# A change to a kernel

A Trainium2 kernel in raw Bass. Each change is traced through the code before it is run; then its result is given, and at the end why.

## The inputs

From the reference program:

~~~python
kernel_name = 'mk_flamingo_gated_d1_seqx_r4_c8a348'
~~~

The reference program's inputs, by name, type and shape:

~~~text
x: float32 [4, 512, 256]
ctx_1024: float32 [4, 512, 256]
g_xattn: float32 [1]
g_ffn: float32 [1]
L0_xattn_wq: float32 [1024, 256]
L0_xattn_wk: float32 [1024, 256]
L0_xattn_wv: float32 [1024, 256]
L0_xattn_wo: float32 [256, 1024]
L0_ffn_shared_up: float32 [2, 128, 256]
L0_ffn_shared_down: float32 [2, 256, 128]
L0_ffn_routed_up: float32 [16, 128, 256]
L0_ffn_routed_down: float32 [16, 256, 128]
L0_ffn_router_w: float32 [16, 256]
~~~

## The kernel

This version passes the check below. Parts that the changes do not touch are left out, as marked.

~~~python
from contextlib import ExitStack
import numpy as np
from concourse import mybir
F32 = mybir.dt.float32
F32R = mybir.dt.float32r
ALU = mybir.AluOpType
ACT = mybir.ActivationFunctionType
AX_X = mybir.AxisListType.X
P = 128
B, L, D = 4, 512, 256
H, DH, W = 16, 64, 64
QUAD = 32
ROPE_BASE = 10000.0
KC = D // P
TT = L // P
G = 4
GD = G * DH
GROUPS = H // G
UNITS = B * GROUPS
CHUNKS = UNITS * G
NS, NR, TOPK = 2, 16, 4
NE = NS + NR
SENT = 8 - TOPK
EPS = 1e-5
SCALE = float(DH) ** -0.5
MASKED = -1e30
PIECE = KC * D
WPIECES = 4 * GROUPS
RAW = 4
WARM_UP = 3
BUFS = 4
ORDER = [("k", 0), ("v", 0), ("q", 0), ("k", 1), ("q", 1), ("v", 1), ("q", 2), ("k", 2), ("v", 2), ("y", 0),
         ("q", 3), ("k", 3), ("v", 3), ("y", 1), ("y", 2), ("y", 3)]
PIECE_OF = {name: i for i, name in enumerate(ORDER)}
LO_ON_V = (0, 1, 2, 4, 6, 7, 8, 10, 12, 14, 16, 18, 20)
OPENED = 5
CLOSING = 61
WEIGHT_STEPS = {5: 9, 6: 10, 7: 11, 8: 12, 9: 13, 11: 14, 13: 15, 41: 16, 45: 17, 49: 18, 51: 19, 53: 20, 55: 21}
PRELOADED = 4
def products(stationary, moving):
    (sh, sl), (mh, ml) = stationary, moving
    return ((sh, mh), (sh, ml), (sl, mh))
def build(nc, x_d, ctx_d, gx_d, gf_d, w_d, e_d, rw_d, cos_d, sin_d, mask_d, ident_d, out_d):
    with ExitStack() as ctx:
        def sb(name, shape, dt=F32):
            return ctx.enter_context(nc.sbuf_tensor(name, shape, dt))
        def sem(name):
            return ctx.enter_context(nc.semaphore(name))
# ... lines 49 to 52 left out
        xTh = [sb(f"xTh{i}", [P, KC, L], F32R) for i in range(2)]
        xTl = [sb(f"xTl{i}", [P, KC, L], F32R) for i in range(2)]
        craw = sb("craw", [P, KC, L])
        cos = sb("cos", [P, L])
        sin = sb("sin", [P, L])
# ... lines 58 to 82 left out
        gate_bc = arena[:, 0:NR * L].rearrange("p (e n) -> p e n", e=NR)
# ... lines 84 to 92 left out
        act_g = sneg_a[:, :, :, :].rearrange("p a t c -> p a (t c)")
        act_f = prob[:, :, :, :].rearrange("p a t c -> p a (t c)")
# ... lines 95 to 104 left out
        gT = craw[0:QUAD, 0, :]
        logits = craw[:, 1, 0:TT * QUAD].rearrange("p (t e) -> p t e", t=TT)
        gate = craw[:, 1, TT * QUAD:2 * TT * QUAD].rearrange("p (t e) -> p t e", t=TT)
        gT_d = nc.dram_tensor("gate_scratch", (B, NR, L), F32).ap()
        ring = [ctx.enter_context(nc.psum_tensor(f"ring{i}", [P, 2, L], F32)) for i in range(2)]
        psS = [ctx.enter_context(nc.psum_tensor(f"psS{i}", [P, TT, P], F32)) for i in range(2)]
        psT = ctx.enter_context(nc.psum_tensor("psT", [P, TT, P], F32))
        psO = ctx.enter_context(nc.psum_tensor("psO", [P, L], F32))
        in_x = [sem(f"in_x{b}") for b in range(B)]
        in_x0 = [sem(f"in_x0_{half}") for half in range(2)]
        in_ctx = sem("in_ctx")
        in_ctx0 = [sem(f"in_ctx0_{kc}") for kc in range(KC)]
        in_raw = [sem(f"in_raw{i}") for i in range(RAW)]
        in_ident, in_rope = sem("in_ident"), sem("in_rope")
        in_const = sem("in_const")
        idle_set = sem("idle_set")
        pool_init = sem("pool_init")
# ... lines 122 to 125 left out
        c_hi, c_lo = sem("c_hi"), sem("c_lo")
# ... lines 127 to 129 left out
        ln_norm = sem("ln_norm")
        xT_pe, xT_hi, xT_lo = sem("xT_pe"), sem("xT_hi"), sem("xT_lo")
# ... lines 132 to 139 left out
        p_pe, p_out = sem("p_pe"), sem("p_out")
        oT_pe, oT_hi, oT_lo = sem("oT_pe"), sem("oT_hi"), sem("oT_lo")
        y_pe, y_out = sem("y_pe"), sem("y_out")
        dve_link, pool_link = sem("dve_link"), sem("pool_link")
        r_pe, r_sub, r_exp = sem("r_pe"), sem("r_sub"), sem("r_exp")
        gT_out, gT_dram = sem("gT_out"), sem("gT_dram")
        xn_turned, x1_turned = sem("xn_turned"), sem("x1_turned")
        gate_in = [sem(f"gate_in{i}") for i in range(NR)]
        up_pe, f_gelu, f_mul = sem("up_pe"), sem("f_gelu"), sem("f_mul")
        f_hi, f_lo, down_pe = sem("f_hi"), sem("f_lo"), sem("down_pe")
        z_out, out_done = sem("z_out"), sem("out_done")
        def slot(i):
            return i if i < NE else i - NE
        def expert_piece(e):
            return WPIECES + e
# ... lines 155 to 185 left out
        experts = [(b, e) for b in range(B) for e in range(NE)]
        N = len(experts)
        after = {n: [] for n in range(N + 2)}
        for e in range(NS + PRELOADED, NE):
            after[e - PRELOADED].append(("w", expert_piece(e)))
        for b in range(B - 1):
            for e, kind in ((3, "stat"), (4, "norm_a"), (4, "norm_b")):
                after[b * NE + e].append((kind, B + b + 1))
            for quarter in range(4):
                after[b * NE + 5 + quarter].append(("turn", 4 * (b + 1) + quarter))
            for e, kind in ((9, "xhi"), (10, "xlo"), (11, "r"), (12, "rexp"), (13, "pick_a"), (14, "pick_b"),
                            (15, "gT")):
                after[b * NE + e].append((kind, b + 1))
            after[b * NE + 15] += [("spread", 4 * (b + 1) + quarter) for quarter in range(4)]
        for b in range(B):
            for quarter, e in enumerate((9, 12, 16, 17)):
                after[b * NE + e].append(("back", 4 * b + quarter))
            after[b * NE + NE + 1].append(("z", b))
        in_ring = ("xT", "q", "k", "v", "y", "r")
# ... lines 205 to 210 left out
        def banks(job):
            if job in ring_at:
                r = ring[ring_at[job] % 2]
                return [r[:, 0, :], r[:, 1, :]]
            return [psT[:, :, :].rearrange("p t c -> p (t c)"),
                    psO[:, :]]
        def both_banks(job):
            return ring[ring_at[job] % 2]
        def rotated(kind, u, pair=1):
            if kind == "k":
                return 2 * u + pair + 1
            return pair + 1 if u == 0 else u + 2
        def joined(kind, u, pair=1):
            return 2 * u + pair + 1 if kind == "k" or u < 2 else u + 3
        def rotations(kind, u):
            if kind == "k" or u == 0:
                return [(rotated(kind, u, pair), slice(pair, pair + 1)) for pair in range(2)]
            return [(rotated(kind, u), slice(0, 2))]
        def released(job):
            kind, n = job
            return {"xT": (xT_lo, n + 1), "q": (qk_mul[0], rotated("q", n)), "k": (qk_mul[1], rotated("k", n)),
                    "v": (v_out, n + 1), "y": (y_out, n + 1),
                    "r": (r_sub, n + 1)}[kind]
        def fillings(u):
            return u // 2 + 1
        def side(j):
            return 0 if j < B else (j - B) % 2
        def wait_w_lo(eng, i):
            on_v = sum(n <= i for n in LO_ON_V)
            if i in LO_ON_V:
                eng.wait_ge(w_lo_v, on_v)
            else:
                eng.wait_ge(w_lo_p, i + 1 - on_v)
        def wait_slot_free(eng, i):
            if i >= NE:
                kind, g = ORDER[slot(i)]
                eng.wait_ge(y_pe if kind == "y" else v_pe, (B - 1) * GROUPS + g + 1)
        def gated_parts(n):
            if n < NS:
                return xTh[1][:, n, :], xTl[1][:, n, :]
            return oTh[:, n % 2, :], oTl[:, n % 2, :]
        def sums(b, kc):
            if b % 2:
                return ring[1][:, kc, :]
            return psS[kc][:, :, :].rearrange("p t c -> p (t c)")
        def z_of(b):
            return x[:, b, :, :].rearrange("p t d -> p (t d)").rearrange("p (k n) -> p k n", k=KC)
# ... lines 258 to 260 left out
        def _(sp):
            def load_piece(i):
                if i >= RAW:
                    sp.wait_ge(w_hi, i - RAW + 1)
                    wait_w_lo(sp, i - RAW)
                src = w_d[i] if i < WPIECES else e_d[i - WPIECES]
                sp.dma_start(raw[:, i % RAW, :], src).then_inc(in_raw[i % RAW], 16)
            def load_ctx(b):
                sp.wait_ge(c_lo, b + 1)
                sp.dma_start(craw[:, :, :], ctx_d[b]).then_inc(in_ctx, 16)
            def shift_values(u):
                sp.wait_ge(v_out, u + 1)
                sp.dma_start(v_sh[W:P, u % 2, :, :], v_al[0:W, u % 2, :, :]).then_inc(v_in[u % 2], 16)
                sp.dma_start(v_sh[0:W, u % 2, 1:TT, :],
                             v_al[W:P, u % 2, 0:TT - 1, :]).then_inc(v_in[u % 2], 16)
            def spread_gates(n):
                b, quarter = divmod(n, 4)
                if quarter == 0:
                    sp.wait_ge(gT_out, b + 1)
                    sp.dma_start(gT_d[b], gT[0:NR, :]).then_inc(gT_dram, 16)
                    sp.wait_ge(gT_dram, 16 * (b + 1))
                for r in range(quarter * NR // 4, (quarter + 1) * NR // 4):
                    if b:
                        sp.wait_ge(f_mul, (b - 1) * NR + r + 1)
                    elif r == 0:
                        sp.wait_ge(qk_rot[0], joined("q", UNITS - 1))
                        sp.wait_ge(qk_rot[1], joined("k", UNITS - 1))
                    elif r == 4:
                        sp.wait_ge(s_pe, CHUNKS)
                        sp.wait_ge(s_exp, CHUNKS)
                    sp.dma_start(gate_bc[:, r, :],
                                 gT_d[b, r].partition_broadcast(P)).then_inc(gate_in[r], 16)
            load_piece(0)
            for kc in range(KC):
                sp.dma_start(craw[:, kc, :], ctx_d[0][:, kc, :]).then_inc(in_ctx0[kc], 16)
            for half in range(2):
                part = slice(2 * half, 2 * half + 2)
                sp.dma_start(x[:, 0, part, :], x_d[0][:, part, :]).then_inc(in_x0[half], 16)
            load_piece(1)
            sp.dma_start(ident[:, :], ident_d).then_inc(in_ident, 16)
            load_piece(2)
            sp.dma_start(cos[:, :], cos_d).then_inc(in_rope, 16)
            sp.dma_start(sin[:, :], sin_d).then_inc(in_rope, 16)
            load_piece(3)
            for dst, src in ((mask[:, :, :], mask_d), (rw[:, :, :], rw_d),
                             (gates_in[:, 0:1], gx_d.partition_broadcast(P)),
                             (gates_in[:, 1:2], gf_d.partition_broadcast(P))):
                sp.dma_start(dst, src).then_inc(in_const, 16)
            def store(b):
                for i in range(4):
                    part = slice(i % 2 * (L // 2), (i % 2 + 1) * (L // 2))
                    sp.wait_ge(z_out, 4 * b + i + 1)
                    sp.dma_start(out_d[b][:, i // 2, part], z_of(b)[:, i // 2, part]).then_inc(out_done, 16)
            def do(job):
                kind, n = job
                if kind == "w" and n + RAW < WPIECES + NE:
                    load_piece(n + RAW)
                elif kind == "q" and n % GROUPS == 0 and n // GROUPS + 1 < B:
                    b = n // GROUPS + 1
                    sp.dma_start(x[:, b, :, :], x_d[b]).then_inc(in_x[b], 16)
                    load_ctx(b)
                elif kind == "v":
                    shift_values(n)
                elif kind == "spread":
                    spread_gates(n)
                elif kind == "z":
                    store(n)
# ... lines 328 to 340 left out
        def _(pool):
            links = [0]
            def link(ins):
                links[0] += 1
                ins.then_inc(pool_link, 1)
                pool.wait_ge(pool_link, links[0])
# ... lines 347 to 352 left out
            def rotate_q(n):
                part = swap[:, 0, :, :]
                pool.wait_ge(qk_swap[0], rotated("q", n))
                link(pool.tensor_tensor(part, part, sin[:, :].unsqueeze(1).to_broadcast(part.shape),
                                        ALU.mult))
                pool.wait_ge(qk_mul[0], rotated("q", n))
                pool.tensor_tensor(qT[:, n % 2, :, :], qT[:, n % 2, :, :], part,
                                   ALU.add).then_inc(qk_rot[0], 1)
            def rotate_pair(i, n, pair):
                part = swap[:, i, pair, :]
                dst = (qT, kT)[i][:, n % 2, pair, W * i:W * i + L]
                pool.wait_ge(qk_swap[i], rotated("qk"[i], n, pair))
                link(pool.tensor_tensor(part, part, sin[:, :], ALU.mult))
                pool.wait_ge(qk_mul[i], rotated("qk"[i], n, pair))
                pool.tensor_tensor(dst, dst, part, ALU.add).then_inc(qk_rot[i], 1)
            def divide(c):
                pool.wait_ge(s_inv, c + 1)
                pool.tensor_tensor(prob[:, c % BUFS, :, :], prob[:, c % BUFS, :, :],
                                   rinv[:, c % BUFS, :].unsqueeze(2).to_broadcast([P, TT, P]),
                                   ALU.mult).then_inc(s_norm, 1)
            def do(job):
                kind, n = job
                if kind == "w" and n not in LO_ON_V:
                    pool.wait_ge(w_hi, n + 1)
                    pool.tensor_tensor(wl[:, slot(n), :], raw[:, n % RAW, :],
                                       wh[:, slot(n), :].bitcast(F32),
                                       ALU.subtract).then_inc(w_lo_p, 1)
                elif kind == "ctx":
                    pool.wait_ge(c_hi, n + 2)
                    pool.tensor_tensor(xTl[1][:, :, :], craw[:, :, :], xTh[1][:, :, :].bitcast(F32),
                                       ALU.subtract).then_inc(c_lo, 1)
                elif kind == "stat":
                    pool.wait_ge(ln_stat, n + 1)
                    if n:
                        pool.wait_ge(ln_norm, n)
                    power = pool.tensor_tensor(rstd[:, :], vare[:, :], mhalf[:, :], ALU.pow)
                    if n == 0:
                        power.then_inc(ln_rstd, 1)
                        return
                    link(power)
                    pool.tensor_tensor(shift[:, :], nmean[:, :], rstd[:, :], ALU.mult).then_inc(ln_rstd, 1)
            do(("stat", 0))
            pool.wait_ge(ln_norm, 1)
            do(("w", 3))
            pool.wait_ge(in_rope, 32)
            rotate_pair(1, 0, 0)
            rotate_pair(1, 0, 1)
            rotate_pair(0, 0, 0)
            rotate_pair(0, 0, 1)
# ... lines 402 to 427 left out
        def _(act):
            def round_bank_pair(dst, job, ready, done):
                act.wait_ge(ready, job[1] + 1)
                two = banks(job)
                if job in ring_at:
                    act.activation(dst[:, :, :], both_banks(job)[:, :, :], ACT.Copy).then_inc(done, 1)
                else:
                    act.activation(dst[:, 0, :], two[0], ACT.Copy)
                    act.activation(dst[:, 1, :], two[1], ACT.Copy).then_inc(done, 1)
            def gelu(n):
                act.wait_ge(up_pe, n + 1)
                if n >= 2:
                    act.wait_ge(f_lo, n - 1)
                act.activation(act_g[:, n % 2, :], ring[0][:, n % 2, :],
                               ACT.Gelu).then_inc(f_gelu, 1)
            def round_gated(n):
                b, e = experts[n]
                if e < NS:
                    act.wait_ge(f_gelu, n + 1)
                else:
                    act.wait_ge(f_mul, b * NR + e - NS + 1)
                if n < NS:
                    act.wait_ge(v_pe, UNITS)
                elif n < NS + 2:
                    act.wait_ge(y_pe, UNITS)
                else:
                    act.wait_ge(down_pe, KC * (n - 1))
                src = act_g if e < NS else act_f
                act.activation(gated_parts(n)[0], src[:, n % 2, :], ACT.Copy).then_inc(f_hi, 1)
            def expert(n):
                if 1 <= n <= N:
                    round_gated(n - 1)
                if n < N:
                    gelu(n)
            def do(job):
                kind, n = job
                if kind == "w":
                    act.wait_ge(in_raw[n % RAW], 16 * (n // RAW + 1))
                    wait_slot_free(act, n)
                    act.activation(wh[:, slot(n), :], raw[:, n % RAW, :], ACT.Copy).then_inc(w_hi, 1)
                elif kind == "ctx" and n == 0:
                    for kc in range(KC):
                        act.wait_ge(in_ctx0[kc], 16)
                        act.activation(xTh[1][:, kc, :], craw[:, kc, :], ACT.Copy).then_inc(c_hi, 1)
                elif kind == "ctx":
                    act.wait_ge(in_ctx, 16 * n)
                    act.wait_ge(v_pe, GROUPS * n)
                    act.activation(xTh[1][:, :, :], craw[:, :, :], ACT.Copy).then_inc(c_hi, 1)
                elif kind == "xT":
                    round_bank_pair(xTh[side(n)], job, xT_pe, xT_hi)
                elif kind == "v":
                    act.wait_ge(v_pe, n + 1)
                    if n >= 2:
                        act.wait_ge(oT_pe, 2 * (n - 1))
                        act.wait_ge(v_in[n % 2], 32 * (fillings(n) - 1))
                    act.activation(v_al[:, n % 2, :, :].rearrange("p t d -> p (t d)"),
                                   both_banks(job)[:, :, :].rearrange("p a n -> p (a n)"),
                                   ACT.Copy).then_inc(v_out, 1)
                elif kind == "expert":
                    expert(n)
                elif kind == "rexp":
                    act.wait_ge(r_sub, n + 1)
                    act.activation(lexp[:, :, :], lex[:, :, :], ACT.Exp).then_inc(r_exp, 1)
                elif kind == "xhi":
                    X = side(B + n)
                    act.wait_ge(xn_turned, 4 * n)
                    if n == 1:
                        act.wait_ge(down_pe, KC * NS)
                    else:
                        act.wait_ge(up_pe, NE * (n - 1))
                        act.wait_ge(r_pe, n - 1)
                    act.activation(xTh[X][:, :, :], xnT, ACT.Copy).then_inc(xT_hi, 1)
                elif kind in ("norm_a", "norm_b"):
                    normalise(n, kind)
            def normalise(j, kind):
                act.wait_ge(ln_rstd, j + 1)
                act.wait_ge(xT_pe, min(j, B + 1))
                if j > B + 1:
                    act.wait_ge(xn_turned, 4 * (j - B - 1))
                for t in range(TT // 2) if kind == "norm_a" else range(TT // 2, TT):
                    last = act.activation(xn[:, t, :], x[:, j % B, t, :], ACT.Identity,
                                          bias=shift[:, t:t + 1], scale=rstd[:, t:t + 1])
                if kind == "norm_b":
                    last.then_inc(ln_norm, 1)
            def softmax_numerator(c):
                act.wait_ge(s_max, c + 1)
                if c >= BUFS:
                    act.wait_ge(p_pe, c - BUFS + 1)
                for t in range(TT):
                    last = act.activation(prob[:, c % BUFS, t, :], sneg[c % BUFS][:, t, :], ACT.Exp,
                                          bias=nmax[:, c % 4, t:t + 1], scale=-1.0,
                                          accum_out=rsum[:, c % 4, t:t + 1])
                last.then_inc(s_exp, 1)
            def copy_transposed(c):
                act.wait_ge(p_pe, c + 1)
                if c >= 4:
                    act.wait_ge(oT_pe, c // 2 - 1)
                act.activation(pT[:, c % 4, :, :], psT[:, :, :], ACT.Copy).then_inc(p_out, 1)
            def round_att(p):
                act.wait_ge(oT_pe, p + 1)
                if p >= 2:
                    act.wait_ge(y_pe, p // 2)
                act.activation(oTh[:, p % 2, :], psO[:, :], ACT.Copy).then_inc(oT_hi, 1)
            for job in (("w", 0), ("ctx", 0), ("w", 1), ("w", 2), ("w", 3), ("xT", 0), ("w", 4), ("w", 5),
                        ("v", 0), ("w", 6)):
                do(job)
            act.wait_ge(in_const, consts)
            act.activation(tg[:, :], gates_in[:, :], ACT.Tanh).then_inc(tg_done, 1)
            act.activation(rw_parts[:, :, 0, :], rw[:, :, :], ACT.Copy).then_inc(rw_hi, 1)
            softmax_numerator(0)
            softmax_numerator(1)
# ... lines 539 to 584 left out
        def _(dve):
            links = [0]
            def link(ins):
                links[0] += 1
                ins.then_inc(dve_link, 1)
                dve.wait_ge(dve_link, links[0])
            def rest_bank_pair(dst, hi, job, hi_done, done):
                dve.wait_ge(hi_done, job[1] + 1)
                two = banks(job)
                if job in ring_at:
                    dve.tensor_tensor(dst[:, :, :], both_banks(job)[:, :, :], hi[:, :, :].bitcast(F32),
                                      ALU.subtract).then_inc(done, 1)
                else:
                    dve.tensor_tensor(dst[:, 0, :], two[0], hi[:, 0, :].bitcast(F32), ALU.subtract)
                    dve.tensor_tensor(dst[:, 1, :], two[1], hi[:, 1, :].bitcast(F32),
                                      ALU.subtract).then_inc(done, 1)
            def statistics(j):
                b = j % B
                if 1 <= j < B:
                    dve.wait_ge(in_x[b], 16)
                elif j:
                    dve.wait_ge(y_out, GROUPS * (b + 1))
                for t in range(TT):
                    if j == 0 and t % 2 == 0:
                        dve.wait_ge(in_x0[t // 2], 16)
                    last = dve.bn_stats(stats[:, t, :], x[:, b, t, :])
                link(last)
                for t in range(TT):
                    last = dve.bn_aggr(mv[:, t, :], stats[:, t, :])
                link(last)
                if j:
                    dve.tensor_scalar(nmean[:, :], mv[:, :, 0], -1.0, None, ALU.mult)
                dve.tensor_scalar(vare[:, :], mv[:, :, 1], EPS, None, ALU.add).then_inc(ln_stat, 1)
            def normalise_first():
                dve.wait_ge(ln_rstd, 1)
                for t in range(TT):
                    last = dve.tensor_scalar(xn[:, t, :], x[:, 0, t, :], mv[:, t, 0:1],
                                             rstd[:, t:t + 1], ALU.subtract, ALU.mult)
                last.then_inc(ln_norm, 1)
            def rotate(job, pair=None):
                kind, u = job
                i = "qk".index(kind)
                if u == 0:
                    dve.wait_ge(in_rope, 32)
                else:
                    dve.wait_ge(qk_rot[i], joined(kind, u - 1))
                if u >= 2:
                    dve.wait_ge(s_pe, G * (u - 1))
                dst = qT[:, u % 2, :, :] if kind == "q" else kT[:, u % 2, :, W:]
                for done, pairs in rotations(kind, u):
                    if pair is not None and pair != pairs.start:
                        continue
                    part = both_banks(job)[:, pairs, :]
                    dve.wait_ge(qk_pe[i], rotated("q", u, pairs.start) if u == 0 else u + 2)
                    dve.stream_shuffle(swap[:, i, pairs, :], part,
                                       [(lane + QUAD // 2) % QUAD for lane in range(QUAD)]
                                       ).then_inc(qk_swap[i], 1)
                    dve.tensor_tensor(dst[:, pairs, :], part,
                                      cos[:, :].unsqueeze(1).to_broadcast(part.shape),
                                      ALU.mult).then_inc(qk_mul[i], 1)
            def turn(dst, src, a):
                blocks = src[QUAD * a:QUAD * (a + 1), :, :].rearrange("p t (k c j) -> p t k c j", k=KC, c=4)
                for c in range(4):
                    to = dst[QUAD * c:QUAD * (c + 1), :, :].rearrange("p k (t a j) -> p t k a j", t=TT, a=4)
                    last = dve.transpose(to[:, :, :, a, :], blocks[:, :, :, c, :])
                return last
            def router(b):
                dve.wait_ge(r_pe, b + 1)
                if b == 0:
                    dve.wait_ge(c_lo, KC + B - 1)
                    dve.memset(gate[:, :, :], 0.0)
                by_tokens = banks(("r", b))[0][0:QUAD, :].rearrange("p (t a j) -> p t a j", t=TT, a=4)
                for a in range(4):
                    last = dve.transpose(logits[QUAD * a:QUAD * (a + 1), :, :], by_tokens[:, :, a, :])
                link(last)
                link(dve.tensor_tensor(lex[:, :, :], logits[:, :, 0:NR], logits[:, :, NR:], ALU.add))
                link(dve.tensor_reduce(lmax[:, :], lex[:, :, :], AX_X, ALU.max))
                dve.tensor_tensor(lex[:, :, :], lex[:, :, :],
                                  lmax[:, :].unsqueeze(2).to_broadcast([P, TT, NR]),
                                  ALU.subtract).then_inc(r_sub, 1)
            def pick_a(b):
                dve.wait_ge(r_exp, b + 1)
                link(dve.tensor_reduce(lsum[:, :], lexp[:, :, :], AX_X, ALU.add))
                link(dve.reciprocal(linv[:, :], lsum[:, :]))
                if b == 0:
                    dve.wait_ge(pool_init, 1)
                link(dve.tensor_tensor(pr[:, :, 0:NR], lexp[:, :, :],
                                       linv[:, :].unsqueeze(2).to_broadcast([P, TT, NR]), ALU.mult))
                for t in range(TT):
                    last = dve.max(top[:, t, :], pr[:, t, 0:NR])
                link(last)
            def pick_b(b):
                link(dve.memset(top[:, :, TOPK:8], -1.0))
                for t in range(TT):
                    last = dve.match_replace(rep[:, t, :], top[:, t, :], pr[:, t, :], -2.0)
                link(last)
                link(dve.scalar_tensor_tensor(gate[:, :, 0:NR], rep[:, :, 0:NR], -1.5, pr[:, :, 0:NR],
                                              ALU.is_lt, ALU.mult))
            def gated(n):
                b, e = experts[n]
                r = e - NS
                dve.wait_ge(f_gelu, n + 1)
                dve.wait_ge(gate_in[r], 16 * (b + 1))
                if b == 0 and r == 0:
                    dve.wait_ge(p_pe, CHUNKS)
                dve.wait_ge(f_hi, n - 1)
                dve.tensor_tensor(act_f[:, n % 2, :], act_g[:, n % 2, :], gate_bc[:, r, :],
                                  ALU.mult).then_inc(f_mul, 1)
            def rest_gated(n):
                b, e = experts[n]
                dve.wait_ge(f_hi, n + 1)
                hi, lo = gated_parts(n)
                src = act_g if e < NS else act_f
                dve.tensor_tensor(lo, src[:, n % 2, :], hi.bitcast(F32),
                                  ALU.subtract).then_inc(f_lo, 1)
            def expert(n):
                if 1 <= n <= N:
                    rest_gated(n - 1)
                if n < N and experts[n][1] >= NS:
                    gated(n)
            def do(job):
# ... lines 706 to 708 left out
                    dve.tensor_tensor(wl[:, slot(n), :], raw[:, n % RAW, :],
                                      wh[:, slot(n), :].bitcast(F32), ALU.subtract
                                      ).then_inc(w_lo_v, 1)
                elif kind == "ctx" and n == 0:
                    for kc in range(KC):
                        dve.wait_ge(c_hi, kc + 1)
                        dve.tensor_tensor(xTl[1][:, kc, :], craw[:, kc, :], xTh[1][:, kc, :].bitcast(F32),
                                          ALU.subtract).then_inc(c_lo, 1)
                elif kind == "stat":
                    statistics(n)
                elif (kind, n) == ("norm", 0):
                    normalise_first()
                elif kind == "xT":
                    rest_bank_pair(xTl[side(n)], xTh[side(n)], job, xT_hi, xT_lo)
                elif kind in "qk":
# ... lines 724 to 748 left out
                elif kind == "turn":
                    b, a = divmod(n, 4)
                    dve.wait_ge(ln_norm, B + b + 1)
                    if b == 1:
                        dve.wait_ge(oT_pe, CHUNKS // 2)
                    turn(xnT, xn, a).then_inc(xn_turned, 1)
                elif kind == "xlo":
                    X = side(B + n)
                    dve.wait_ge(xT_hi, B + n + 1)
                    dve.tensor_tensor(xTl[X][:, :, :], xnT, xTh[X][:, :, :].bitcast(F32),
                                      ALU.subtract).then_inc(xT_lo, 1)
                elif kind == "back":
                    b, a = divmod(n, 4)
                    dve.wait_ge(y_out, GROUPS * (b + 1))
                    if b == 0:
                        dve.wait_ge(oT_pe, CHUNKS // 2)
                    turn(x1T, x[:, b, :, :], a).then_inc(x1_turned, 1)
                elif kind == "expert":
                    expert(n)
                elif kind == "z":
                    dve.wait_ge(x1_turned, 4 * (n + 1))
                    for i in range(4):
                        kc, part = i // 2, slice(i % 2 * (L // 2), (i % 2 + 1) * (L // 2))
                        dve.wait_ge(down_pe, KC * (NE * (n + 1) - 1) + kc + 1)
                        dve.scalar_tensor_tensor(z_of(n)[:, kc, part], sums(n, kc)[:, part],
                                                 tg[:, 1:2], x1T[:, kc, part],
                                                 ALU.mult, ALU.add).then_inc(z_out, 1)
            def score_max(c):
                dve.wait_ge(s_pe, c + 1)
                if c == 0:
                    dve.wait_ge(in_const, consts)
                if c >= BUFS:
                    dve.wait_ge(s_exp, c - BUFS + 1)
                for t in range(TT):
                    last = dve.tensor_tensor_reduce(sneg[c % BUFS][:, t, :], psS[c % 2][:, t, :],
                                                    mask[:, min(t, 1), :], -SCALE, -MASKED * 1e3,
                                                    ALU.add, ALU.min, nmax[:, c % 4, t:t + 1])
                last.then_inc(s_max, 1)
            def invert(c):
                dve.wait_ge(s_exp, c + 1)
                if c >= BUFS:
                    dve.wait_ge(s_norm, c - BUFS + 1)
                dve.reciprocal(rinv[:, c % BUFS, :], rsum[:, c % BUFS, :]).then_inc(s_inv, 1)
            def rest_att(p):
                dve.wait_ge(oT_hi, p + 1)
                dve.tensor_tensor(oTl[:, p % 2, :], psO[:, :], oTh[:, p % 2, :].bitcast(F32),
                                  ALU.subtract).then_inc(oT_lo, 1)
            for job in (("w", 0), ("ctx", 0), ("stat", 0), ("w", 1), ("w", 2), ("norm", 0)):
                do(job)
            rotate(("k", 0), 0)
            do(("xT", 0))
            rotate(("k", 0), 1)
            do(("w", 4))
            rotate(("q", 0))
            rotate(("k", 1), 0)
# ... lines 804 to 820 left out
            for c, jobs in steps:
                if c == G + 3:
                    dve.wait_ge(rw_hi, 1)
                    dve.tensor_tensor(rw_parts[:, :, 1, :], rw[:, :, :],
                                      rw_parts[:, :, 0, :].bitcast(F32), ALU.subtract).then_inc(rw_lo, 1)
                if c % 2 == 0:
                    score_max(c)
                    score_max(c + 1)
                invert(c - 1)
                if c in attended:
                    rest_att(attended[c])
                for job in jobs:
                    do(job)
            invert(60)
            router(0)
            score_max(62)
            invert(61)
            rest_att(29)
            score_max(63)
            pick_a(0)
# ... lines 841 to 861 left out
        def _(pe):
            def product(out, stationary, moving, start=True, stop=True, check=False):
                n = len(stationary)
                for i, (s, m) in enumerate(zip(stationary, moving)):
                    for j, (a, b) in enumerate(products(s, m)):
                        last = pe.matmul(out, a, b, start=start and i == 0 and j == 0,
                                         stop=stop and i == n - 1 and j == 2,
                                         skip_group_check=check)
                return last
            def weights(i):
                pe.wait_ge(w_hi, i + 1)
                wait_w_lo(pe, i)
            def cols(i, a, n):
                return wh[:, slot(i), a:a + n], wl[:, slot(i), a:a + n]
            def keep_warm(count):
                bank = psS[0][:, :, :].rearrange("p t c -> p (t c)")
                for _ in range(count):
                    pe.matmul(bank, idle[:, 0:P], idle[:, :],
                              start=True, stop=True)
            def claim(job):
                if job == last_y:
                    pe.wait_ge(*released(ring_jobs[-1]))
                elif job in ring_at:
                    at = ring_jobs.index(job)
                    if at >= 2:
                        pe.wait_ge(*released(ring_jobs[at - 2]))
                elif job[0] == "r":
                    pe.wait_ge(p_out, CHUNKS)
                    pe.wait_ge(r_sub, job[1])
            def up(n):
                b, e = experts[n]
                i = expert_piece(e)
                if b == 0:
                    weights(i)
                if n < 2:
                    pe.wait_ge(*released(("r", 0)))
                else:
                    pe.wait_ge(f_gelu, n - 1)
                if e == 0:
                    pe.wait_ge(xT_lo, B + b + 1)
                X = side(B + b)
                product(ring[0][:, n % 2, :], [cols(i, kc * P, P) for kc in range(KC)],
                        [(xTh[X][:, kc, :], xTl[X][:, kc, :]) for kc in range(KC)]
                        ).then_inc(up_pe, 1)
            def down(n):
                b, e = experts[n]
# ... lines 908 to 919 left out
            def expert(n):
                if n < N - 1:
                    up(n)
                if n == N - 2:
                    up(n + 1)
                if n >= 4:
                    down(n - 2)
            def do(job):
# ... lines 928 to 941 left out
                elif kind in "qk":
# ... lines 943 to 949 left out
                    X = 0 if kind == "q" else 1
# ... lines 951 to 980 left out
                elif kind == "r":
                    pe.wait_ge(rw_lo, 1)
                    pe.wait_ge(xT_lo, B + n + 1)
                    X = side(B + n)
# ... lines 985 to 990 left out
            def scores(c):
                u, h = divmod(c, G)
                pe.wait_ge(qk_rot[0], joined("q", u, h // 2))
                pe.wait_ge(qk_rot[1], joined("k", u, h // 2))
                if c:
                    pe.wait_ge(s_max, c)
                for blk in range(L // W):
                    t, e = divmod(blk, 2)
                    for odd in range(2):
                        rows = slice(odd * DH, odd * DH + DH)
                        last = pe.matmul(psS[odd][e * W:(e + 1) * W, t, :],
                                         qT[rows, u % 2, h // 2, blk * W:(blk + 1) * W],
                                         kT[rows, u % 2, h // 2, blk * W:(blk + 2) * W],
                                         start=True, stop=True)
                        if blk == L // W - 1:
                            last.then_inc(s_pe, 1)
            def transpose_probs(c):
                pe.wait_ge(s_norm, c + 1)
                if c:
                    pe.wait_ge(p_out, c)
                for t in range(TT):
                    last = pe.transpose(psT[:, t, :], prob[:, c % BUFS, t, :], ident[:, :])
                last.then_inc(p_pe, 1)
            def values(p):
                u, pair = divmod(p, 2)
                pe.wait_ge(p_out, 2 * p + 2)
                if pair == 0:
                    pe.wait_ge(v_out, u + 1)
                    pe.wait_ge(v_in[u % 2], 32 * fillings(u))
                if p:
                    pe.wait_ge(oT_lo, p)
                else:
                    pe.wait_ge(pool_init, 1)
                for blk in range(L // W):
                    t, e = divmod(blk, 2)
                    v = v_al if e else v_sh
                    for h in range(2):
                        head = 2 * pair + h
                        last = pe.matmul(psO[h * DH:(h + 1) * DH, blk * W:(blk + 1) * W],
                                         v[:, u % 2, t, head * DH:(head + 1) * DH],
                                         pT[:, (2 * p + h) % 4, t, e * W:(e + 1) * W],
                                         start=True, stop=True)
                last.then_inc(oT_pe, 1)
            pe.wait_ge(idle_set, 1)
            keep_warm(WARM_UP)
            do(("k", 0))
            do(("v", 0))
            do(("xT", 0))
            keep_warm(1)
            do(("q", 0))
            do(("k", 1))
            scores(0)
# ... lines 1043 to 1084 left out
_OUT = ((B, L, D), "float32")
# ... lines 1086 to 1090 left out
    cos = np.ascontiguousarray(np.cos(ang).astype(np.float32))
    sin = np.sin(ang).astype(np.float32) * np.where(row % QUAD < QUAD // 2, -1, 1).astype(np.float32)[:, None]
# ... lines 1093 to 1097 left out
    return cos, np.ascontiguousarray(sin), mask, np.eye(P, dtype=np.float32)
def kernel(x, ctx_1024, g_xattn, g_ffn, L0_xattn_wq, L0_xattn_wk, L0_xattn_wv, L0_xattn_wo,
# ... lines 1100 to 1103 left out
    def a(v):
        return np.asarray(v)
# ... lines 1106 to 1119 left out
    cos, sin, mask, ident = tables()
# ... lines 1121 to 1124 left out
    args = [nc.dram_tensor(k, v.shape, F32, kind="ExternalInput").ap() for k, v in arrays.items()]
    args.append(nc.dram_tensor("out", (B, P, KC, L), F32, kind="ExternalOutput").ap())
# ... lines 1127 to 1130 left out
~~~

## The check

Each version is built for the chip and then run in the instruction-level simulator with its race detector on. The run must end, and the outputs must be finite and agree with the reference within bounds. A version can fail by a data race, a semaphore race, a deadlock, NaN or inf, wrong values, a read of memory that it has not written, or a refusal by the build. The simulator fills memory that was never written with NaN and refuses most reads of bytes that still belong to an earlier tile.

## Change 1, to the kernel above

~~~diff
--- before.py
+++ after.py
@@ -27,12 +27,12 @@
 PIECE = KC * D
 WPIECES = 4 * GROUPS
 RAW = 4
-WARM_UP = 3
+WARM_UP = 5
 BUFS = 4
 ORDER = [("k", 0), ("v", 0), ("q", 0), ("k", 1), ("q", 1), ("v", 1), ("q", 2), ("k", 2), ("v", 2), ("y", 0),
          ("q", 3), ("k", 3), ("v", 3), ("y", 1), ("y", 2), ("y", 3)]
 PIECE_OF = {name: i for i, name in enumerate(ORDER)}
-LO_ON_V = (0, 1, 2, 4, 6, 7, 8, 10, 12, 14, 16, 18, 20)
+LO_ON_V = (0, 2, 4, 6, 7, 8, 10, 12, 14, 16, 18, 20)
 OPENED = 5
 CLOSING = 61
 WEIGHT_STEPS = {5: 9, 6: 10, 7: 11, 8: 12, 9: 13, 11: 14, 13: 15, 41: 16, 45: 17, 49: 18, 51: 19, 53: 20, 55: 21}
@@ -115,7 +115,7 @@
         in_ctx = sem("in_ctx")
         in_ctx0 = [sem(f"in_ctx0_{kc}") for kc in range(KC)]
         in_raw = [sem(f"in_raw{i}") for i in range(RAW)]
-        in_ident, in_rope = sem("in_ident"), sem("in_rope")
+        in_ident, in_cos, in_sin = sem("in_ident"), sem("in_cos"), sem("in_sin")
         in_const = sem("in_const")
         idle_set = sem("idle_set")
         pool_init = sem("pool_init")
@@ -191,14 +191,18 @@
         for b in range(B - 1):
             for e, kind in ((3, "stat"), (4, "norm_a"), (4, "norm_b")):
                 after[b * NE + e].append((kind, B + b + 1))
-            for quarter in range(4):
-                after[b * NE + 5 + quarter].append(("turn", 4 * (b + 1) + quarter))
-            for e, kind in ((9, "xhi"), (10, "xlo"), (11, "r"), (12, "rexp"), (13, "pick_a"), (14, "pick_b"),
-                            (15, "gT")):
+            if b == 0:
+                after[7].append(("xT", B + 1))
+            else:
+                for quarter in range(4):
+                    after[b * NE + 5 + quarter].append(("turn", 4 * (b + 1) + quarter))
+                after[b * NE + 9].append(("xhi", b + 1))
+                after[b * NE + 10].append(("xlo", b + 1))
+            for e, kind in ((11, "r"), (12, "rexp"), (13, "pick_a"), (14, "pick_b"), (15, "gT")):
                 after[b * NE + e].append((kind, b + 1))
             after[b * NE + 15] += [("spread", 4 * (b + 1) + quarter) for quarter in range(4)]
-        for b in range(B):
-            for quarter, e in enumerate((9, 12, 16, 17)):
+        for b, slots in enumerate(((9, 11, 16, 17), (2, 11, 16, 17), (2, 11, 16, 17), (3, 5, 7, 9))):
+            for quarter, e in enumerate(slots):
                 after[b * NE + e].append(("back", 4 * b + quarter))
             after[b * NE + NE + 1].append(("z", b))
         in_ring = ("xT", "q", "k", "v", "y", "r")
@@ -290,17 +294,17 @@
                         sp.wait_ge(s_exp, CHUNKS)
                     sp.dma_start(gate_bc[:, r, :],
                                  gT_d[b, r].partition_broadcast(P)).then_inc(gate_in[r], 16)
+            for half in range(2):
+                part = slice(2 * half, 2 * half + 2)
+                sp.dma_start(x[:, 0, part, :], x_d[0][:, part, :]).then_inc(in_x0[half], 16)
             load_piece(0)
             for kc in range(KC):
                 sp.dma_start(craw[:, kc, :], ctx_d[0][:, kc, :]).then_inc(in_ctx0[kc], 16)
-            for half in range(2):
-                part = slice(2 * half, 2 * half + 2)
-                sp.dma_start(x[:, 0, part, :], x_d[0][:, part, :]).then_inc(in_x0[half], 16)
             load_piece(1)
+            sp.dma_start(cos[:, :], cos_d).then_inc(in_cos, 16)
             sp.dma_start(ident[:, :], ident_d).then_inc(in_ident, 16)
+            sp.dma_start(sin[:, :], sin_d).then_inc(in_sin, 16)
             load_piece(2)
-            sp.dma_start(cos[:, :], cos_d).then_inc(in_rope, 16)
-            sp.dma_start(sin[:, :], sin_d).then_inc(in_rope, 16)
             load_piece(3)
             for dst, src in ((mask[:, :, :], mask_d), (rw[:, :, :], rw_d),
                              (gates_in[:, 0:1], gx_d.partition_broadcast(P)),
@@ -392,10 +396,10 @@
                     link(power)
                     pool.tensor_tensor(shift[:, :], nmean[:, :], rstd[:, :], ALU.mult).then_inc(ln_rstd, 1)
             do(("stat", 0))
-            pool.wait_ge(ln_norm, 1)
+            do(("w", 1))
+            pool.wait_ge(in_sin, 16)
+            rotate_pair(1, 0, 0)
             do(("w", 3))
-            pool.wait_ge(in_rope, 32)
-            rotate_pair(1, 0, 0)
             rotate_pair(1, 0, 1)
             rotate_pair(0, 0, 0)
             rotate_pair(0, 0, 1)
@@ -436,8 +440,11 @@
                     act.activation(dst[:, 1, :], two[1], ACT.Copy).then_inc(done, 1)
             def gelu(n):
                 act.wait_ge(up_pe, n + 1)
-                if n >= 2:
+                if n >= 2 and experts[n - 2][1] < NS:
                     act.wait_ge(f_lo, n - 1)
+                elif n >= 2:
+                    b, e = experts[n - 2]
+                    act.wait_ge(f_mul, b * NR + e - NS + 1)
                 act.activation(act_g[:, n % 2, :], ring[0][:, n % 2, :],
                                ACT.Gelu).then_inc(f_gelu, 1)
             def round_gated(n):
@@ -452,8 +459,8 @@
                     act.wait_ge(y_pe, UNITS)
                 else:
                     act.wait_ge(down_pe, KC * (n - 1))
-                src = act_g if e < NS else act_f
-                act.activation(gated_parts(n)[0], src[:, n % 2, :], ACT.Copy).then_inc(f_hi, 1)
+                src = act_g[:, n % 2, :] if e < NS else act_f[:, n % 4, :]
+                act.activation(gated_parts(n)[0], src, ACT.Copy).then_inc(f_hi, 1)
             def expert(n):
                 if 1 <= n <= N:
                     round_gated(n - 1)
@@ -490,20 +497,17 @@
                     act.activation(lexp[:, :, :], lex[:, :, :], ACT.Exp).then_inc(r_exp, 1)
                 elif kind == "xhi":
                     X = side(B + n)
-                    act.wait_ge(xn_turned, 4 * n)
-                    if n == 1:
-                        act.wait_ge(down_pe, KC * NS)
-                    else:
-                        act.wait_ge(up_pe, NE * (n - 1))
-                        act.wait_ge(r_pe, n - 1)
+                    act.wait_ge(xn_turned, 4 * (n - 1))
+                    act.wait_ge(up_pe, NE * (n - 1))
+                    act.wait_ge(r_pe, n - 1)
                     act.activation(xTh[X][:, :, :], xnT, ACT.Copy).then_inc(xT_hi, 1)
                 elif kind in ("norm_a", "norm_b"):
                     normalise(n, kind)
             def normalise(j, kind):
                 act.wait_ge(ln_rstd, j + 1)
-                act.wait_ge(xT_pe, min(j, B + 1))
-                if j > B + 1:
-                    act.wait_ge(xn_turned, 4 * (j - B - 1))
+                act.wait_ge(xT_pe, min(j, B + 2))
+                if j > B + 2:
+                    act.wait_ge(xn_turned, 4 * (j - B - 2))
                 for t in range(TT // 2) if kind == "norm_a" else range(TT // 2, TT):
                     last = act.activation(xn[:, t, :], x[:, j % B, t, :], ACT.Identity,
                                           bias=shift[:, t:t + 1], scale=rstd[:, t:t + 1])
@@ -528,7 +532,7 @@
                 if p >= 2:
                     act.wait_ge(y_pe, p // 2)
                 act.activation(oTh[:, p % 2, :], psO[:, :], ACT.Copy).then_inc(oT_hi, 1)
-            for job in (("w", 0), ("ctx", 0), ("w", 1), ("w", 2), ("w", 3), ("xT", 0), ("w", 4), ("w", 5),
+            for job in (("w", 0), ("ctx", 0), ("w", 1), ("xT", 0), ("w", 2), ("w", 3), ("w", 4), ("w", 5),
                         ("v", 0), ("w", 6)):
                 do(job)
             act.wait_ge(in_const, consts)
@@ -615,17 +619,22 @@
                 if j:
                     dve.tensor_scalar(nmean[:, :], mv[:, :, 0], -1.0, None, ALU.mult)
                 dve.tensor_scalar(vare[:, :], mv[:, :, 1], EPS, None, ALU.add).then_inc(ln_stat, 1)
-            def normalise_first():
+            def normalise_first(half):
                 dve.wait_ge(ln_rstd, 1)
-                for t in range(TT):
+                for t in range(2 * half, 2 * half + 2):
                     last = dve.tensor_scalar(xn[:, t, :], x[:, 0, t, :], mv[:, t, 0:1],
                                              rstd[:, t:t + 1], ALU.subtract, ALU.mult)
-                last.then_inc(ln_norm, 1)
+                if half:
+                    last.then_inc(ln_norm, 1)
+            def rest_ctx(kc):
+                dve.wait_ge(c_hi, kc + 1)
+                dve.tensor_tensor(xTl[1][:, kc, :], craw[:, kc, :], xTh[1][:, kc, :].bitcast(F32),
+                                  ALU.subtract).then_inc(c_lo, 1)
             def rotate(job, pair=None):
                 kind, u = job
                 i = "qk".index(kind)
                 if u == 0:
-                    dve.wait_ge(in_rope, 32)
+                    dve.wait_ge(in_cos, 16)
                 else:
                     dve.wait_ge(qk_rot[i], joined(kind, u - 1))
                 if u >= 2:
@@ -687,15 +696,14 @@
                 dve.wait_ge(gate_in[r], 16 * (b + 1))
                 if b == 0 and r == 0:
                     dve.wait_ge(p_pe, CHUNKS)
-                dve.wait_ge(f_hi, n - 1)
-                dve.tensor_tensor(act_f[:, n % 2, :], act_g[:, n % 2, :], gate_bc[:, r, :],
+                dve.tensor_tensor(act_f[:, n % 4, :], act_g[:, n % 2, :], gate_bc[:, r, :],
                                   ALU.mult).then_inc(f_mul, 1)
             def rest_gated(n):
                 b, e = experts[n]
                 dve.wait_ge(f_hi, n + 1)
                 hi, lo = gated_parts(n)
-                src = act_g if e < NS else act_f
-                dve.tensor_tensor(lo, src[:, n % 2, :], hi.bitcast(F32),
+                src = act_g[:, n % 2, :] if e < NS else act_f[:, n % 4, :]
+                dve.tensor_tensor(lo, src, hi.bitcast(F32),
                                   ALU.subtract).then_inc(f_lo, 1)
             def expert(n):
                 if 1 <= n <= N:
@@ -709,15 +717,8 @@
                     dve.tensor_tensor(wl[:, slot(n), :], raw[:, n % RAW, :],
                                       wh[:, slot(n), :].bitcast(F32), ALU.subtract
                                       ).then_inc(w_lo_v, 1)
-                elif kind == "ctx" and n == 0:
-                    for kc in range(KC):
-                        dve.wait_ge(c_hi, kc + 1)
-                        dve.tensor_tensor(xTl[1][:, kc, :], craw[:, kc, :], xTh[1][:, kc, :].bitcast(F32),
-                                          ALU.subtract).then_inc(c_lo, 1)
                 elif kind == "stat":
                     statistics(n)
-                elif (kind, n) == ("norm", 0):
-                    normalise_first()
                 elif kind == "xT":
                     rest_bank_pair(xTl[side(n)], xTh[side(n)], job, xT_hi, xT_lo)
                 elif kind in "qk":
@@ -749,8 +750,6 @@
                 elif kind == "turn":
                     b, a = divmod(n, 4)
                     dve.wait_ge(ln_norm, B + b + 1)
-                    if b == 1:
-                        dve.wait_ge(oT_pe, CHUNKS // 2)
                     turn(xnT, xn, a).then_inc(xn_turned, 1)
                 elif kind == "xlo":
                     X = side(B + n)
@@ -793,11 +792,16 @@
                 dve.wait_ge(oT_hi, p + 1)
                 dve.tensor_tensor(oTl[:, p % 2, :], psO[:, :], oTh[:, p % 2, :].bitcast(F32),
                                   ALU.subtract).then_inc(oT_lo, 1)
-            for job in (("w", 0), ("ctx", 0), ("stat", 0), ("w", 1), ("w", 2), ("norm", 0)):
-                do(job)
+            do(("stat", 0))
+            do(("w", 0))
+            rest_ctx(0)
+            normalise_first(0)
+            rest_ctx(1)
+            normalise_first(1)
             rotate(("k", 0), 0)
+            rotate(("k", 0), 1)
             do(("xT", 0))
-            rotate(("k", 0), 1)
+            do(("w", 2))
             do(("w", 4))
             rotate(("q", 0))
             rotate(("k", 1), 0)
@@ -826,15 +830,18 @@
                 if c % 2 == 0:
                     score_max(c)
                     score_max(c + 1)
-                invert(c - 1)
+                if c < CLOSING - 1:
+                    invert(c - 1)
                 if c in attended:
                     rest_att(attended[c])
                 for job in jobs:
+                    if (c, job[0]) == (CLOSING - 2, "xT"):
+                        invert(CLOSING - 2)
                     do(job)
             invert(60)
             router(0)
+            invert(61)
             score_max(62)
-            invert(61)
             rest_att(29)
             score_max(63)
             pick_a(0)
@@ -885,8 +892,11 @@
                     at = ring_jobs.index(job)
                     if at >= 2:
                         pe.wait_ge(*released(ring_jobs[at - 2]))
+                elif job[0] == "xT":
+                    pe.wait_ge(p_out, CHUNKS)
+                    pe.wait_ge(oT_lo, CHUNKS // 2)
                 elif job[0] == "r":
-                    pe.wait_ge(p_out, CHUNKS)
+                    pe.wait_ge(xT_lo, B + 2)
                     pe.wait_ge(r_sub, job[1])
             def up(n):
                 b, e = experts[n]
@@ -1034,9 +1044,8 @@
             pe.wait_ge(idle_set, 1)
             keep_warm(WARM_UP)
             do(("k", 0))
+            do(("xT", 0))
             do(("v", 0))
-            do(("xT", 0))
-            keep_warm(1)
             do(("q", 0))
             do(("k", 1))
             scores(0)
~~~

### Trace

1. Inventory, in diff order.
- `WARM_UP` 3→5: more matmuls on `psS[0]`. `LO_ON_V` drops 1.
- `in_rope` becomes `in_cos` and `in_sin`.
- Schedule: b=0 replaces turn/xhi/xlo by `("xT", B+1)` in `after[7]`; `back` slots move.
- SP loads: x first, cos before ident, sin before piece 2.
- Pool opening: `w 1` in, `ln_norm` wait out, `w 3` between rotations.
- ACT: `gelu` wait, `act_f` slot n%4, `xhi` and `normalise` waits, `xT 0` before `w 2`.
- DVE: split normalise and `rest_ctx`; `gated` loses its `f_hi` wait; `turn` loses its `oT_pe` wait; opening reordered; `invert` 59 and 61 move.
- PE: `claim` gains an xT branch, the r branch changes; `xT 0` precedes `v 0`; one `keep_warm` goes.

2. Weight remainders. The DVE now runs w 0, 2, 4; Pool runs 1, 3. For i=1, `on_v`=1 and the wait is `w_lo_p >= 1`. For i=3, `on_v`=2 and it is `w_lo_p >= 2`. For i=4, `w_lo_v >= 3`. At i=22, `on_v`=12, giving `w_lo_p >= 11`, one above the old count, matching the extra Pool piece. Counts agree.

3. Opening loads. `load_piece(0..3)` has no wait, so SP is never blocked there. The first half of x signals `in_x0[0]`, the second `in_x0[1]`; `statistics(0)` waits for each. cos is read only by DVE `rotate`, which waits `in_cos`; sin only by Pool, which waits `in_sin` before its first rotation. Each new semaphore receives one DMA of 16.

4. Can the opening lock?
- ACT: w 0, ctx halves, w 1, then `xT 0`, which needs `xT_pe >= 1`.
- PE: k 0 (w 0 and ctx remainders from the DVE), then xT 0, which needs xn, written by `normalise_first` before any DVE rotation.
- DVE: stat 0, w 0, both ctx remainders and both normalise halves, then both halves of k 0, then xT 0. Nothing there needs PE beyond k 0 and xT 0.
- - Pool: w 1 needs `w_hi >= 2`, which ACT gives before xT 0. w 3 needs `w_hi >= 4`, after ACT's xT 0, itself independent of Pool's w 1 and w 3.
- v 0 needs piece 1 (Pool); q 0 needs piece 2, made by DVE `do(("w", 2))` before `rotate(("q", 0))`.
The printed waits close without a cycle, claims aside.

5. The removed Pool `ln_norm >= 1` wait. Does `rstd` lose protection? `stat` with n=1 still does `pool.wait_ge(ln_norm, n)` before overwriting `rstd`. `w 1` writes a distinct `wl` slot. Closed.

6. Which banks does xT 0 use? In the passing order PE ran k 0, v 0, xT 0, while the DVE ran k 0 pair 1 after xT 0. Had xT 0 held a ring place, one of the three jobs would wait for a release that comes too late. So xT 0 uses the `psT`/`psO` arm. The new `elif job[0] == "xT"` in `claim` waits `p_out >= 64` and `oT_lo >= 32`. If `do(("xT", 0))` calls `claim`, PE stops for ever. The call site in PE's `do` is left out, so the printed lines do not decide this. A guard there for n=0 would make the branch serve only xT 5.

7. xT 5. PE reaches it after expert 7. Norm 5 runs at 4 and brings `ln_norm` to 6. Output goes to `psT` and `psO`: last readers are `copy_transposed(63)` (`p_out` 64) and `rest_att(31)` (`oT_lo` 32), both awaited by the new claim. ACT writes `xTh[1]`, since side(5)=1. The old wait was `down_pe >= 4`, because experts 0 and 1 keep gated parts there. By expert 7 PE has issued `down(5)`; where `down(0)` and `down(1)` are issued is left out, but they belong ahead of `down(2)`. The Trainium skill's TensorE page states that matmuls start and complete in program order, so `xT_pe >= 6` covers them. `xTl[1]` is written after `xT_hi`.

8. r 1 reuses `psT`: `xT_lo >= 6` means ACT and DVE have finished reading both banks. `up` for b=1 waits the same value. Layout: `turn` places token t·128+a·32+j and feature k·128+32c+lane, the plain transposed layout that the PE path already gives for b=0. Values agree.

9. Counts after that. The first `turn` is now for b=2, so `xn_turned` is 4 when `xhi` n=2 waits 4·(2−1)=4. `xhi` n=2 writes `xTh[0]` after `up_pe >= 18` and `r_pe >= 1`; n=3 waits 36 and 2. `xT_hi` is 6 after xT 5 and 7 after xhi 2, equal to `B + n + 1`. Normalise j=6 waits `xT_pe >= 6`; j=7 waits `xn_turned >= 4`. All match. The dropped `oT_pe >= 32` in `turn` is met earlier by DVE's `back` for b=0.

10. `back` for b=1 begins at expert 20; `z` of b=0, which reads `x1T`, runs at 19 on the same DVE queue. For b=3 the slots 57 to 63 precede z at 73. `x1_turned` reaches 4(n+1) each time. Could x1T share bytes with xnT? The old order ran `back` at 9 before `xlo` at 10, so they are distinct.

11. Four-deep `act_f`. `prob` has BUFS=4 slots, so n%4 is in bounds. `gated(6)` rewrites slot 2, last read by `round_gated(2)` and `rest_gated(2)`; `rest_gated(5)` has already waited `f_hi >= 6`. First use waits `p_pe >= 64`.

12. `gelu(n)` rewrites `act_g[n%2]`. For a routed expert n−2 the only reader is `gated(n-2)`; for n=4, (b,e)=(0,2) and the wait is `f_mul >= 1`, exactly that instruction. For n=20, n−2=18 is a shared expert of b=1, and `f_lo >= 19` stands. Closed.

13. Inversions. Steps up to 58 and 59 run c−1; at 59 the xT job triggers `invert(59)`, and step 60 skips it. The step table is left out, so that xT sits at 59 is unseen. `invert(61)` needs softmax 61, whose maxima came in step 60; ACT's and PE's closing orders are unseen too.

14. Weighing. No printed line shows a race or wrong count. The riskiest new access is xT 5 into `psT`/`psO` and then `xTh[1]`, closed by the `p_out`/`oT_lo` claim and PE completion order. What remains is a hang through `claim(("xT", 0))` or the closing order, neither shown by a printed line. The forecast is a pass.

Verdict before the run: it passes the check (chance of passing: 77 in 100).

### Result

The version deadlocked.

~~~text
DeadlockException: Deadlock detected!
simulate(): machine quiescent with 24 timeline(s) still parked — deadlock:
  core 0 I-2227: parked on SemWait { wait: SyncWait { sync_type: semaphore, id: 131, ant_name: Some("xT_hi"), wait_mode: sem_ge_imm, wait_value: Some(1), wait_reg: None }, receive_overhead_ns: 7 }
  core 0 I-3914: parked on SemWait { wait: SyncWait { sync_type: semaphore, id: 151, ant_name: Some("p_out"), wait_mode: sem_ge_imm, wait_value: Some(64), wait_reg: None }, receive_overhead_ns: 12 }
  core 0 I-394: parked on SemWait { wait: SyncWait { sync_type: semaphore, id: 119, ant_name: Some("w_hi"), wait_mode: sem_ge_imm, wait_value: Some(4), wait_reg: None }, receive_overhead_ns: 35 }
  core 0 I-74: parked on SemWait { wait: SyncWait { sync_type: semaphore, id: 119, ant_name: Some("w_hi"), wait_mode: sem_ge_imm, wait_value: Some(3), wait_reg: None }, receive_overhead_ns: 0 }
  core 0 I-860: parked on SemWait { wait: SyncWait { sync_type: semaphore, id: 130, ant_name: Some("xT_pe"), wait_mode: sem_ge_imm, wait_value: Some(1), wait_reg: None }, receive_overhead_ns: 8 }
[cut]
~~~

## Trying a fix

Step 6 names this stop: I-3914's `p_out` wait of 64 matches `claim(("xT", 0))`, and I-860 and I-2227 await `xT_pe` and `xT_hi` of 1 behind it. The new branch must exempt job 0; only `("xT", B + 1)` follows the last chunk.

~~~diff
--- before.py
+++ after.py
@@ -893,5 +893,5 @@
                     if at >= 2:
                         pe.wait_ge(*released(ring_jobs[at - 2]))
-                elif job[0] == "xT":
+                elif job == ("xT", B + 1):
                     pe.wait_ge(p_out, CHUNKS)
                     pe.wait_ge(oT_lo, CHUNKS // 2)
~~~

The opening xT 0 then takes the still unused `psT` and `psO` with no wait, while xT 5 keeps both of its waits. r 0 is likely in the ring, so its changed branch should not stop it. The unseen step table, the closing order and a race that the early stop hid remain as risks; none shows in the printed lines, so a pass is likely. Chance of passing: 88 in 100.

The patched version failed with a data race.

~~~text
RaceCondition: Single-core race (core 0)
WRITE(pT) without proper synchronization with prior op READ(pT) which is DVE instruction #909, but this WRITE is only synchronized with DVE instructions through #908.
Prior Instruction I-3400 : DVE TensorScalarPtr wait:S[down_pe]>=35 out=[dt.float32@x_set:[[4096, 128], [1, 256]]] in=[dt.float32@psS0_set:[[512, 128], [1, 256]], dt.float32@tg_set+1:[[2, 128], [1, 1]], dt.float32@pT_set+1024:[[2048, 128], [1, 256]]] op0=AluOpType.mult reverse0=False op1=AluOpType.add reverse1=False apply_transpose=False is_tensor_scalar_addr=False is_scalar_tensor_tensor=True is_tensor_tensor_scan=False negate_second_output=False  update:S[z_out]++1
Current Instruction I-3413 : DVE StreamTranspose wait:S[y_out]>=8 out=[dt.float32@pT_set+1024:[[2048, 32], [128, 4], [512, 2], [1, 32]]] in=[dt.float32@x_set+1024:[[4096, 32], [128, 8], [1, 32]]] 
~~~

### A second try, on top of the first

The first fault is gone; a race it hid now shows. Prior I-3400, DVE #909, is the first instruction of `z` 0: its `down_pe` 35 is 2·17 + 0 + 1, and it reads `x1T` at `pT_set+1024`. I-3413, waiting `y_out` 8, is `back` for b=1 writing those bytes, ordered only through #908. The slots `(2, 11, 16, 17)` moved it from step 27 to 20, right behind `z` 0 at 19. In between, `f_hi` 20 and `f_gelu` 21 depend only on DVE work before `z` 0. `x1_turned` guards only the opposite direction. `back` must await `z` of b−1, `z_out >= 4 * b`. Putting this in `back` keeps the new slots and mends b=2 at step 38, which has the same slip behind `z` 1.

~~~diff
--- before.py
+++ after.py
@@ -762,4 +762,6 @@
                     if b == 0:
                         dve.wait_ge(oT_pe, CHUNKS // 2)
+                    if b:
+                        dve.wait_ge(z_out, 4 * b)
                     turn(x1T, x[:, b, :, :], a).then_inc(x1_turned, 1)
                 elif kind == "expert":
~~~

Each `z` raises `z_out` four times, so 4, 8 and 12 mean that all reads of the previous `x1T` are complete. Those instructions stand earlier in the DVE queue, at steps 19, 37 and 55 against 20, 38 and 57, so no hang follows. The four-deep `act_f` is ordered through `f_mul` and `f_gelu`. A later race hidden by this stop is the remaining risk; a pass is likely. Chance of passing: 87 in 100.

The patched version passed the check.

The run confirms both patches together, in the simulator only and not on a chip. Together they cure both faults: job 0 no longer waits for the last chunk, and `back` awaits `z`. For b=3 the `z_out` wait adds nothing, since `f_hi` 57 already depends on the `f_mul` of `gated(56)`, issued behind `z` 2. No part of the change is given up.

## Why change 1 failed

The rule comes from the code: a wait must not need an increment that is queued behind its own result. `p_out` is raised only by `copy_transposed`, which ACT reaches after the opening list that holds `("xT", 0)`. Before the change, an xT job outside the ring matched no wait in `claim`. At job 0 the printed code has given `psT` and `psO` no earlier user. A chip would hang too, because no engine can raise `p_out`; not run.

The second rule: an overwrite by a compute instruction must be ordered after the completion of every earlier compute read of those bytes, and a place further back in the same engine's queue does not supply that. Before the change, `back` for b=1 came at step 27. By then `rest_gated` had waited for an `f_hi` that follows the `f_mul` of a `gated` issued behind `z` 0, so those reads were covered without a wait of their own.

The trace in hindsight. Step 6 reached the exact wait and the right counts, then set it aside because the xT call site in PE's `do` is left out: "the printed lines do not decide this". It imagined "a guard there for n=0" without evidence.

The diff settled most of it. It adds `elif job[0] == "xT":` inside `claim`, so xT jobs pass through `claim`, and it shows no edit to PE's xT branch in `do`. The old code had no reason to exempt job 0, for which `claim` did nothing. The new condition does not look at `job[1]`, while PE's opening still prints `do(("xT", 0))`.

Step 4 called the opening free of a cycle, "claims aside", and so excluded the part that held the fault. Step 14 then forecast a pass over a named hang that no line had closed.

Step 10 rested the reuse of `x1T` by `back` for b=1 on `z` of b=0 being earlier "on the same DVE queue". Queue order alone is not a completion wait, and once the deadlock was gone the check reported exactly this pair as a race. The slot move from 9 to 2 was the line to question: it took away the steps that had ordered the two. Step 14's "No printed line shows a race" is false for the same reason: the printed slots put `back` for b=1 right behind `z` of b=0, with no printed wait between them that covers its reads.

To carry over. When a new wait is added to a helper by job kind, apply it to every job of that kind, the first included, and check that its count can be reached before that job. A left-out call site that the diff does not touch is no reason to suppose a guard. When a job moves earlier, find which waits between its old and new place had ordered it after the last readers of what it overwrites; for compute instructions, a place in the same queue does not replace them.
